# A change to a kernel

A Trainium2 kernel in raw Bass. Each change is traced through the code before it is run; then its result is given, and at the end why.

## The inputs

From the reference program:

~~~python
kernel_name = 'mk_flamingo_gated_d1_seqx_r8_3ce19a'
~~~

The reference program's inputs, by name, type and shape:

~~~text
x: float32 [64, 64, 128]
ctx_1024: float32 [64, 64, 128]
mask_Bx1xS2_if1: int32 [64, 1, 64]
g_xattn: float32 [1]
g_ffn: float32 [1]
L0_xattn_Wq: float32 [128, 128]
L0_xattn_bq: float32 [128]
L0_xattn_Wk: float32 [128, 128]
L0_xattn_bk: float32 [128]
L0_xattn_Wv: float32 [128, 128]
L0_xattn_bv: float32 [128]
L0_xattn_Wo: float32 [128, 128]
L0_xattn_bo: float32 [128]
L0_ffn_W1: float32 [8, 128, 512]
L0_ffn_b1: float32 [8, 512]
L0_ffn_W2: float32 [8, 512, 128]
L0_ffn_b2: float32 [8, 128]
L0_ffn_Wr: float32 [128, 8]
L0_ffn_br: float32 [8]
~~~

## The kernel

This version passes the check below. Parts that the changes do not touch are left out, as marked.

~~~python
import math
from contextlib import ExitStack
import numpy as np
import concourse.bass as bass
from concourse import mybir
F32 = mybir.dt.float32
F16 = mybir.dt.float16
I32 = mybir.dt.int32
ALU = mybir.AluOpType
ACT = mybir.ActivationFunctionType
AX = mybir.AxisListType
PE_ENGINE, SP_ENGINE = mybir.EngineType.PE, mybir.EngineType.SP
P = 128
B, S, D = 64, 64, 128
H, HD = 16, 8
T = B * S // P
NE, FF = 8, 512
FC = FF // P
NS = T + NE - 1
NA = 4
STK = 32
ROW_MASK = 25
MASKED = -60000.0
SCALE = 1.0 / math.sqrt(HD)
EPS = 1e-5
OUT_OF_RANGE = 8192
RING = 4
GOT = 20
W_SCALE = 64.0
QX = D + NE
ROW = 144
R_LOGIT, R_MEAN, R_VAR, R_STD, R_GATE, R_ID = 128, 136, 137, 138, 139, 140
CAP = 33 * P
SORTED = NE * CAP + P
GRP = 4
CHUNKS = ((0, 4), (4, 8), (8, 16), (16, 24), (24, 32))
GROUPS = ((0, 6), (6, 13), (13, 20), (20, 27), (27, 32))
EARLY = 2
SPLIT = GROUPS[EARLY][1]
N1 = math.ceil((SPLIT * P - NE * (P - 1)) / P)
N2 = NS - N1
PACK = 8
W1N, W2N = math.ceil(N1 / PACK), math.ceil(N2 / PACK)
F0 = SPLIT + 14
STEPS = F0 + NS + 3
FRING = 20
C_ID, C_COS, C_SIN, C_IOTA, C_REV, C_POW, C_EPS, C_OCT, NCF = 0, 128, 136, 144, 184, 192, 193, 194, 202
K_ID, K_TRI, K_ONE, K_EXP, K_SEL, K_BASE, NCH = 0, 128, 256, 384, 1408, 2432, 2440
def constants():
    f = np.zeros((P, NCF), np.float32)
    h = np.zeros((P, NCH), np.float16)
    r = np.arange(P)
    f[:, C_ID:C_ID + P] = np.eye(P)
    half = HD // 2
# ... lines 55 to 59 left out
    f[:, C_COS:C_COS + HD] = np.tile(c, (P // S, 1))
    f[:, C_SIN:C_SIN + HD] = np.tile(s, (P // S, 1))
# ... lines 62 to 80 left out
def wait(eng, sem, n):
    if n > 0:
        eng.wait_ge(sem, n)
def alone(eng, passed):
    eng.sem_inc(passed, 1)
def build(nc, x, ctx_t, mask, g_x, g_f, Wq, bq, Wk, bk, Wv, bv, Wo, bo, W1, W1r, W2, b2, Wr, br,
          x_t, WoN, const_f, const_h, const_i, rows, out):
    stack = ExitStack()
    with stack:
        def sb(name, shape, dt=F32):
            return stack.enter_context(nc.sbuf_tensor(name, shape, dt))
        def sem(name):
            return stack.enter_context(nc.semaphore(name))
# ... lines 94 to 102 left out
        exp_h = ch[:, K_EXP:K_EXP + NE * P].rearrange("p (e n) -> p e n", e=NE)
# ... lines 104 to 126 left out
        tg = sb("tg", [P, 2])
        warm = sb("warm", [P, 2])
        mask_i = sb("mask_i", [P, T], I32)
        mask_f = sb("mask_f", [P, T])
        mask_s = sb("mask_s", [P, T])
        mask_b = sb("mask_b", [P, T])
        br_bc = sb("br_bc", [P, NE])
        w1_f = sb("w1_f", [P, 2, FF])
        w1_h = sb("w1_h", [P, NE, FF], F16)
        w1_l = sb("w1_l", [P, NE, FF], F16)
        w2_f = sb("w2_f", [P, NE, FC, D])
        w1_r = sb("w1_r", [P, 2, FF])
        b2_f = sb("b2_f", [P, D])
        b2_h = sb("b2_h", [P, D], F16)
        x_all = sb("x_all", [P, T, ROW])
        x_int = x_all[:, :, :].bitcast(I32)
        xt_all = sb("xt_all", [P, T, P])
        ct_all = sb("ct_all", [P, T, P])
        st6 = sb("st6", [P, 2, 6])
        mv = sb("mv", [P, T, 2])
        rvar = sb("rvar", [P, T, 1])
        rstd = sb("rstd", [P, T, 1])
        qk = sb("qk", [P, 2, 2 * D])
        rot = sb("rot", [P, 2, 2 * D])
        rot_s = sb("rot_s", [P, 2, 2 * D])
        WIN = 2 * H * STK + 8
        stk = sb("stk", [P, 2, WIN], F16)
        kT = sb("kT", [P, 2, NA, P], F16)
# ... lines 155 to 170 left out
        gate = sb("gate", [P, T])
# ... lines 172 to 192 left out
        off_f = sb("off_f", [1, 2, NS])
        off_i = sb("off_i", [1, NS], I32)
        blank = sb("blank", [P, ROW])
        blank_i = blank[:, :].bitcast(I32)
        got = sb("got", [P, GOT, ROW])
        got_i = got[:, :, :].bitcast(I32)
        z = sb("z", [P, 2, D])
        gT = sb("gT", [P, 2, 2, P], F16)
        hT = sb("hT", [P, 2, FC, P])
        fin = sb("fin", [P, FRING, D])
        ps = [stack.enter_context(nc.psum_tensor(f"ps{i}", [P, 1024], F32)) for i in range(4)]
        bank = [ps[i // 2][:, 512 * (i % 2):512 * (i % 2) + 512] for i in range(8)]
        ps_st = ps[0]
        ps_s = ps[1]
        ps_onT = bank[4][:, 0:P]
        ps_op = bank[4][:, P:P + QX]
        ps_rank = bank[4][:, 272:272 + 8 * NE]
        ps_end = bank[4][:, 344:344 + NE]
        ps_stk = bank[5].bitcast(F16)
# ... lines 212 to 241 left out
        (g_var, g_std, g_step, g_dif, g_exp, g_oh, g_sum, g_rank, g_dest, g_gate, g_end, g_endi, g_off, g_te, g_read) = (
            sem(n) for n in (
                "route_var_eps", "route_rstd", "route_step", "route_differences", "route_exp", "route_onehot",
                "route_counted", "route_ranks", "route_places", "route_gates", "route_ends", "route_ends_copied",
                "tile_offsets", "tile_experts", "route_ranks_read"))
        r_logit, r_first, r_dest = (sem(n) for n in ("route_logit_steps", "route_first_steps", "route_place_steps"))
        g_sent = [sem("early_rows_scattered"), sem("late_rows_scattered")]
        g_fill = sem("blank_rows_stored")
        sp_passed, pool_passed, act_passed = sem("sp_passed"), sem("pool_passed"), sem("act_passed")
        f_z, f_T, f_hi, f_lo, f_h, f_gelu, f_y, f_fin = (sem(n) for n in (
            "ffn_normalised", "ffn_transposed", "ffn_hi", "ffn_lo", "ffn_hidden", "ffn_gelu", "ffn_y", "ffn_final"))
        f_got = [sem(f"ffn_pair_loaded{i}") for i in range(GOT // 2)]
        f_st = [sem(f"ffn_pair_scattered{i}") for i in range(FRING // 2)]
        ct_d = ctx_t.rearrange("d (t n) -> d t n", n=P)
        xt_d = x_t.rearrange("d (t n) -> d t n", n=P)
        x_d = x.rearrange("b s d -> (b s) d").rearrange("(t p) d -> p t d", p=P)
        out_d = out.rearrange("b s d -> (b s) d")
        vec = lambda a: a.rearrange("(o n) -> o n", o=1)
        def chunk_of(t):
            return next(c for c, (a, b) in enumerate(CHUNKS) if a <= t < b)
        def heads(a, first, n):
            return a[:, first:first + n * STK].rearrange("p (h r) -> p h r", r=STK)
        def q_stack(par):
            return heads(stk[:, par, :], 0, H)
        def k_stack(par):
            return heads(stk[:, par, :], H * STK + 8, H)
        def over_h(a, n):
            return a.rearrange("p (o d) -> p o d", o=1).broadcast_to([P, n, HD])
        def pipeline(step):
            for i in range(STEPS):
                step(i)
        def live(t):
            return 0 <= t < T
        def tile(u):
            return 0 <= u < NS
        def t_bank(u):
            return 6 if u < 4 else 6 + u % 2
        def y_bank(u):
            return 5 if u < 4 else (5, 0)[u % 2]
        def pair(u):
            return (u + N1 % 2) // 2
        def pair_count(u, ring):
            return 16 * sum(1 for v in range(NS) if pair(v) % ring == pair(u) % ring and pair(v) <= pair(u))
        def out_step(u):
            return F0 + 5 + u // 2 if u < 3 else min(max(SCATTER_AT) - 2 + u, STEPS - 1)
        def used(which, u):
            return max((v + 1 for v in range(u) if which(v) == which(u)), default=0)
        def sum_at(g):
            return (GROUPS[g][0] if g < len(GROUPS) else T) + g
        def oh_at(g):
            return slice(sum_at(g) + 1, sum_at(g + 1))
        GROUP_AT = {b - 1 + 6: g for g, (a, b) in enumerate(GROUPS)}
        STATS_AT = {i: (4 + 2 * i, 5 + 2 * i) if i < 4 else (i + 8,) for i in range(T - 8)}
        RSTD_AT = {1: 1, 3: 2, 7: 3, 11: 4, 15: 5, 19: 6, 23: 7}
        SCATTER_AT = {**{i: 1 for i in (*range(15, 21), *range(22, 32))}, 32: 4, 36: 3, 37: 2, 38: 2, 41: 3, 42: 2}
        EXPERT_AT = {4 + 3 * e: e for e in range(NE)}
        block = stack.enter_context(nc.Block())
        @block.sync
        def _(sp):
            sp.dma_start(wq_t[:, :], Wq).then_inc(s_wq, 16)
            sp.dma_start(wr_n[:, :], Wr).then_inc(s_wr, 16)
            a, b = CHUNKS[0]
            sp.dma_start(x_all[:, a:b, 0:D], x_d[:, a:b, :]).then_inc(s_x[0], 16)
            sp.dma_start(wk_t[:, :], Wk).then_inc(s_wkv, 16)
            sp.dma_start(mask_i[:, :], mask).then_inc(s_mk, 16)
# ... lines 307 to 311 left out
            a, b = CHUNKS[1]
            sp.dma_start(x_all[:, a:b, 0:D], x_d[:, a:b, :]).then_inc(s_x[1], 16)
            sp.dma_start(wo_t[:, :], Wo).then_inc(s_vo, 16)
            sp.dma_start(wo_n[:, :], WoN).then_inc(s_vo, 16)
# ... lines 316 to 322 left out
            def rows_of(c):
                a, b = CHUNKS[c]
                sp.dma_start(x_all[:, a:b, 0:D], x_d[:, a:b, :]).then_inc(s_x[c], 16)
            def columns_of(c):
                a, b = CHUNKS[c]
                sp.dma_start(xt_all[:, a:b, :], xt_d[:, a:b, :]).then_inc(s_xt[c], 16)
            def context_of(c):
                a, b = CHUNKS[c]
                sp.dma_start(ct_all[:, a:b, :], ct_d[:, a:b, :]).then_inc(s_xt[c], 16)
            def step(i):
                t = i - 1
                if live(t):
                    s, par = t % RING, t % 2
                    sp.wait_ge(kT_ev, t + 1)
                    alone(sp, sp_passed)
                    if t < RING:
                        sp.wait_ge(s_kz if t < 2 else s_kz2, 1)
                        alone(sp, sp_passed)
                    wait(sp, st_done, t - RING + 1)
                    alone(sp, sp_passed)
                    for g in range(4):
                        r = slice(STK * g, STK * g + STK)
                        sp.dma_start(kbd[r, s, g // 2, :, g % 2, :],
                                     kT[r, par, :, :].rearrange("p a (b k) -> p (a b) k", b=2)).then_inc(kbd_ld[s], 16)
                if i in (3, 9, 15):
                    columns_of(2 + (i - 3) // 6)
                if i in (5, 11, 17):
                    context_of(2 + (i - 5) // 6)
                if i in (6, 12):
                    rows_of(3 + (i - 6) // 6)
                if i == 2:
                    sp.dma_start(ids[:, :], const_i).then_inc(s_ids, 16)
                if i == 14:
                    sp.wait_ge(s_zb, 1)
                    alone(sp, sp_passed)
                    for r in (0, 32):
                        sp.dma_start(b2_f[r:r + NE, :], b2).then_inc(s_bld, 16)
                if i in EXPERT_AT:
                    e = EXPERT_AT[i]
                    wait(sp, s_w1lo, e - 1)
                    alone(sp, sp_passed)
                    sp.dma_start(w1_f[:, e % 2, :], W1[e, :, :]).then_inc(s_w1ld[e % 2], 16)
                    sp.dma_start(w1_r[:, e % 2, :], W1r[e, :, :]).then_inc(s_w1ld[e % 2], 16)
                    sp.dma_start(w2_f[:, e, :, :], W2[e, :, :].rearrange("(c p) d -> p c d", p=P)).then_inc(s_w2ld, 16)
            pipeline(step)
            def row_tile(t, slot, offset):
                wait(sp, f_fin, t - GOT + 1)
                alone(sp, sp_passed)
                if t >= GOT:
                    u = t - GOT
                    sp.wait_ge(f_st[pair(u) % (FRING // 2)], pair_count(u, FRING // 2))
                    alone(sp, sp_passed)
                sp.dma_start(got[:, slot, :], rows[bass.ds(offset, P), :]).then_inc(f_got[pair(t) % (GOT // 2)], 16)
            def offsets(t, b):
                return nc.values_load_multi_w_load_instructions(
                    off_i[0:1, t:min(t + 8, b)], engines=[SP_ENGINE], min_val=0, max_val=SORTED - P,
                    skip_runtime_bounds_check_because="a tile starts in the region of its expert or on the last blank rows")[1]
            def row_tiles(a, b, offs):
                for t in range(a, b):
                    if t > a and (t - a) % 8 == 0:
                        offs = offsets(t, b)
                    row_tile(t, t % GOT, offs[(t - a) % 8])
# ... lines 385 to 412 left out
            def rstd_of(c):
                ts = slice(c * GRP, (c + 1) * GRP)
                pool.wait_ge(rv1, c + 1)
                pool.tensor_tensor(rstd[:, ts, :], rvar[:, ts, :],
                                   cf[:, C_POW:C_POW + 1].rearrange("p (o n) -> p o n", o=1).broadcast_to([P, GRP, 1]),
                                   ALU.pow).then_inc(rs1, 1)
            def rstd2_of(g):
                a, b = GROUPS[g]
                pool.wait_ge(g_var, g + 1)
                pool.tensor_tensor(x_all[:, a:b, R_STD:R_STD + 1], rvar2[:, a:b, :],
                                   cf[:, C_POW:C_POW + 1].rearrange("p (o n) -> p o n", o=1).broadcast_to([P, b - a, 1]),
                                   ALU.pow).then_inc(g_std, 1)
            rstd_of(0)
            sent = [0]
            def scatter():
                t = sent[0]
                g = next(n for n, (a, b) in enumerate(GROUPS) if a <= t < b)
                pool.wait_ge(g_dest, g + 1)
                pool.wait_ge(g_gate, g + 1)
                alone(pool, pool_passed)
                pool.indirect_dma_start(
                    out=rows, out_offset=bass.IndirectOffsetOnAxis(ap=dest_i[:, t:t + 1], axis=0),
                    in_=x_all[:, t, :], in_offset=None,
                    bounds_check=SORTED - 1, oob_is_err=False).then_inc(g_sent[t >= SPLIT], 16)
                sent[0] += 1
            def step(i):
                t = i - 1
                if live(t):
                    par = t % 2
                    pool.wait_ge(hi_done, 2 * t + 2)
                    wait(pool, stk_done, t - 1)
                    f = rot[:, par, :].rearrange("p (h d) -> p h d", d=HD)
                    win = heads(stk[:, par, :], 0, 2 * H)
                    pool.tensor_tensor(win[:, :, 16:24], f, win[:, :, 8:16], ALU.subtract).then_inc(lo_done, 1)
                for _ in range(SCATTER_AT.get(i, 0)):
                    scatter()
                t = i
                if live(t):
                    par = t % 2
                    pool.wait_ge(qe_ev, t + 1)
                    pool.wait_ge(k_ev, t + 1)
                    wait(pool, hi_done, 2 * t - 2)
                    wait(pool, lo_done, t - 1)
                    f = qk[:, par, :].rearrange("p (h d) -> p h d", d=HD)
                    swapped = qk[:, par, :].rearrange("p (c two) -> p c two", two=2)[:, :, ::-1]
                    sin_p = sin_t.rearrange("p (o c two) -> p o c two", o=1, two=2).broadcast_to([P, 2 * H, HD // 2, 2])
                    pool.tensor_tensor(rot[:, par, :].rearrange("p (h d) -> p h d", d=HD), f, over_h(cos_t, 2 * H),
                                       ALU.mult).then_inc(rope1, 1)
                    pool.tensor_tensor(rot_s[:, par, :].rearrange("p (h c two) -> p h c two", c=HD // 2, two=2),
                                       qk[:, par, :].rearrange("p (h c two) -> p h c two", c=HD // 2, two=2)[:, :, :, ::-1],
                                       sin_p, ALU.mult).then_inc(rope2, 1)
                    pool.wait_ge(rope2, t + 1)
                    pool.tensor_tensor(rot[:, par, :], rot[:, par, :], rot_s[:, par, :], ALU.add).then_inc(rope_done, 1)
                if i in RSTD_AT:
                    rstd_of(RSTD_AT[i])
                if i in GROUP_AT:
                    rstd2_of(GROUP_AT[i])
                if i == 4:
                    pool.memset(blank[:, :], 0.0).then_inc(s_blank, 1)
                    pool.wait_ge(s_blank, 1)
                    pool.memset(blank_i[:, R_ID:R_ID + 1], OUT_OF_RANGE).then_inc(s_blank, 1)
                    pool.memset(x_all[:, :, R_ID:ROW], 0.0).then_inc(s_idc, 1)
                for u in range(NS):
                    if out_step(u) != i:
                        continue
                    pool.wait_ge(f_fin, u + 1)
                    alone(pool, pool_passed)
                    pool.indirect_dma_start(
                        out=out_d, out_offset=bass.IndirectOffsetOnAxis(ap=got_i[:, u % GOT, R_ID:R_ID + 1], axis=0),
                        in_=fin[:, u % FRING, :], in_offset=None,
                        bounds_check=B * S - 1, oob_is_err=False).then_inc(f_st[pair(u) % (FRING // 2)], 16)
# ... lines 484 to 487 left out
        def _(act):
# ... lines 489 to 499 left out
            def step(i):
# ... lines 501 to 546 left out
                if live(t):
# ... lines 548 to 552 left out
                    for b in range(2):
                        for hh in range(2):
                            act.activation(vx[64 * hh:64 * hh + 64, s, b, :, 16 * hh:16 * hh + HD],
                                           v_ps[64 * b:64 * b + 64, :, hh, :], ACT.Copy).then_inc(v_ev, 1)
                t = i - 5
                if live(t):
                    act.wait_ge(onT_done, t + 1)
                    wait(act, op_done, t - 1)
                    act.activation(onT[:, t % 2, :], ps_onT, ACT.Copy).then_inc(onT_ev, 1)
                if i - 2 in EXPERT_AT:
                    e = EXPERT_AT[i - 2]
                    act.wait_ge(s_w1c, e + 1)
                    act.activation(w1_h[:, e, :], w1_f[:, e % 2, :], ACT.Copy, scale=W_SCALE).then_inc(s_w1hi, 1)
                if i - 2 in GROUP_AT:
                    g = GROUP_AT[i - 2]
                    a, b = GROUPS[g]
                    act.wait_ge(g_dif, g + 1)
                    act.activation(lexp[:, a:b, :], ldif[:, a:b, :], ACT.Exp).then_inc(g_exp, 1)
                u = i - F0 - 1
                if tile(u):
                    act.wait_ge(f_h, u + 1)
                    wait(act, f_y, u - 1)
                    act.activation(hT[:, u % 2, :, :].rearrange("p c n -> p (c n)"), bank[2 + u % 2], ACT.Gelu,
                                   scale=1.0 / W_SCALE).then_inc(f_gelu, 1)
            pipeline(step)
        @block.tensor
        def _(pe):
            pe.wait_ge(s_wq, 16)
            pe.wait_ge(s_wr, 16)
            pe.wait_ge(s_avg, 1)
            pe.matmul(bank[0][:, 0:D], avg[:, :], wq_t[:, :], start=True, stop=True)
            pe.matmul(bank[0][:, D:QX], avg[:, :], wr_n[:, :], start=True, stop=True).then_inc(s_means, 1)
            def rank_of(g):
                a, b = GROUPS[g]
# ... lines 587 to 597 left out
                if g in (EARLY, len(GROUPS) - 1):
                    mm = pe.matmul(ps_end, ones_h, oh[:, sum_at(g + 1), :], start=True, stop=True)
                mm.then_inc(g_rank, 1)
            experts, words = {}, {}
            def expert_numbers(u):
                if u in (0, N1):
                    a, b = (0, W1N) if u < N1 else (W1N, W1N + W2N)
                    pe.wait_ge(g_te, 1 if u < N1 else 2)
                    words.update(enumerate(nc.values_load_multi_w_load_instructions(
                        te_w[0:1, a:b], engines=[PE_ENGINE], min_val=0, max_val=8 ** PACK - 1,
                        skip_runtime_bounds_check_because="eight digits of 0 to 7, each a sum of seven comparisons")[1]))
                v = u if u < N1 else u - N1
                experts[u] = pe.snap((words[v // PACK] >> (3 * (v % PACK))) & 7)
            def rows_transposed(u):
                if u == 0:
                    pe.wait_ge(s_w1lo, NE)
                    pe.wait_ge(s_w2ld, 16 * NE)
                    pe.wait_ge(s_bh, 3)
                    pe.wait_ge(v_ev, 4 * T)
                if u == 5:
                    pe.wait_ge(on_done, T)
                pe.wait_ge(f_z, u + 1)
                if u < 6:
                    wait(pe, f_lo, used(t_bank, u))
                pe.transpose(bank[t_bank(u)][:, 0:P], z[:, u % 2, :], ident).then_inc(f_T, 1)
            def first_layer(u):
                e, par = experts[u], u % 2
# ... lines 625 to 627 left out
                for c in range(FC):
# ... lines 629 to 632 left out
                    pe.matmul(o, w_h, gT[:, par, 1, :], start=False, stop=False)
                    mm = pe.matmul(o, w_l, gT[:, par, 0, :], start=False, stop=True)
                mm.then_inc(f_h, 1)
            def second_layer(u):
                e, par = experts.pop(u), u % 2
                if u == 0:
                    pe.wait_ge(mxT_ev, T)
                if u == 5:
                    pe.wait_ge(p_rdy, T)
                pe.wait_ge(f_gelu, u + 1)
                if u < 6 or u == NS - 1:
                    wait(pe, f_fin, used(y_bank, u))
                o = bank[y_bank(u)][:, 0:D]
                one = exp_h[:, bass.ds(e, 1), :].rearrange("p o n -> p (o n)")
                pe.matmul(o, one, b2_h[:, :], start=True, stop=False)
                for c in range(FC):
                    mm = pe.matmul(o, hT[:, par, c, :], w2_f[:, bass.ds(e, 1), c, :].rearrange("p o n -> p (o n)"),
                                   start=False, stop=(c == FC - 1))
                mm.then_inc(f_y, 1)
            def step(i):
                t = i
                if live(t):
                    par = t % 2
                    if t == 0:
                        pe.wait_ge(s_wc, 3)
                        pe.wait_ge(s_ks, 1)
                        pe.wait_ge(s_bq, 2)
                        pe.wait_ge(s_const, 16)
# ... lines 661 to 666 left out
                    pe.matmul(ps_kv, ct_all[:, t, :], wkv[:, :], start=True, stop=False)
                    pe.matmul(ps_kv[:, 0:D], pick, bk_h[:, :], start=False, stop=True).then_inc(qkv_done, 1)
                t = i - 1
                if live(t):
# ... lines 671 to 722 left out
                if live(t):
# ... lines 724 to 728 left out
                    for j in range(8):
                        pe.matmul(ps_st[:, P * j:P * j + P], sel_h[:, j, :], mxT[:, par, :], start=True, stop=False)
                        for b in range(2):
                            c = P * j + S * b
                            mm = pe.matmul(ps_st[:, c:c + S],
                                           kbd[:, s, j % 2, 2 * (j // 2) + b, :, :].rearrange("p h k -> p (h k)"),
                                           qT[:, s, j // 2, S * b:S * b + S], start=False, stop=(b == 1))
                    mm.then_inc(st_done, 1)
                if i - 2 in GROUP_AT:
                    if live(i - 5):
                        pe.wait_ge(onT_ev, i - 4)
                    else:
                        pe.wait_ge(x2_done, T)
                    rank_of(GROUP_AT[i - 2])
                t = i - 5
                if live(t):
                    pe.wait_ge(onT_ev, t + 1)
                    pe.matmul(ps_op, pick, c_h[:, :], start=True, stop=False)
                    pe.matmul(ps_op, onT[:, t % 2, :], wo_x[:, :], start=False, stop=True).then_inc(op_done, 1)
                if tile(i - F0):
                    expert_numbers(i - F0)
                if tile(i - F0 - 2):
                    second_layer(i - F0 - 2)
                t = i - 2
                if live(t):
                    pe.wait_ge(mx_done, t + 1)
                    pe.wait_ge(qT_ev, min(T, t + 2))
                    wait(pe, mxT_ev, t)
                    pe.transpose(ps_mx, mx[:, t % 2, :], ident_h).then_inc(mxT_done, 1)
                if i == 4:
                    pe.wait_ge(s_prep, 5)
                    pe.wait_ge(s_wow, 2)
                    pe.wait_ge(s_idw, 1)
                    pe.matmul(bank[4][:, P:P + QX], c_bc[:, :], id_wr[:, :], start=True, stop=True).then_inc(s_c, 1)
            pipeline(step)
        @block.vector
        def _(dve):
# ... lines 766 to 774 left out
            def stats_of(t):
                if t == CHUNKS[chunk_of(t)][0]:
                    dve.wait_ge(s_x[chunk_of(t)], 16)
                dve.bn_stats(st6[:, t % 2, :], x_all[:, t, 0:D]).then_inc(bn_s, 1)
                dve.wait_ge(bn_s, t + 1)
                dve.bn_aggr(mv[:, t, :], st6[:, t % 2, :]).then_inc(bn_a, 1)
                if t % GRP == GRP - 1:
                    dve.wait_ge(bn_a, t + 1)
                    ts = slice(t + 1 - GRP, t + 1)
                    dve.tensor_scalar(rvar[:, ts, :], mv[:, ts, 1:2], EPS, None, ALU.add).then_inc(rv1, 1)
# ... lines 785 to 791 left out
            dve.tensor_tensor(wqx[:, D:QX], wr_n[:, :], bank[0][:, D:QX], ALU.subtract).then_inc(s_wc, 1)
            dve.tensor_tensor(id_wr[:, P:QX], wr_n[:, :], bank[0][:, D:QX], ALU.subtract).then_inc(s_wc, 1)
            dve.wait_ge(s_kb, 32)
            up, low = slice(0, 64), slice(32, 64)
            dve.tensor_scalar(bk_h[up, :], bk_f[up, :], W_SCALE, None, ALU.mult).then_inc(s_bq, 1)
            dve.wait_ge(s_bq, 1)
            dve.scalar_tensor_tensor(out=bk_h[low, :], in0=bk_f[low, :], scalar=W_SCALE, in1=bk_h[low, :],
                                     op0=ALU.mult, op1=ALU.subtract).then_inc(s_bq, 1)
            dve.wait_ge(s_mk, 16)
            dve.tensor_copy(mask_f[:, :], mask_i[:, :]).then_inc(s_mn, 1)
            dve.wait_ge(s_mn, 1)
            dve.tensor_scalar(mask_f[:, :], mask_f[:, :], 0.0, None, ALU.not_equal).then_inc(s_mn, 1)
            dve.wait_ge(s_mn, 2)
            dve.tensor_scalar(mask_b[:, :], mask_f[:, :], 1.0, -MASKED, ALU.subtract, ALU.mult).then_inc(s_mb, 1)
            dve.tensor_scalar(mask_s[:, :], mask_f[:, :], 1.0 / W_SCALE, None, ALU.mult).then_inc(s_mb, 1)
            def output_bias():
                dve.wait_ge(s_cf, 16)
                dve.wait_ge(s_vo, 64)
                dve.tensor_copy(id_wr[:, 0:P], ident).then_inc(s_idw, 1)
                dve.tensor_tensor(c_tmp[:, :], wo_n[:, :], bv_bc[:, :], ALU.mult).then_inc(s_prep, 1)
                dve.wait_ge(s_prep, 1)
                dve.tensor_reduce(c_col[:, 0:1], c_tmp[:, :], AX.X, ALU.add).then_inc(s_prep, 1)
                dve.wait_ge(s_prep, 2)
                dve.tensor_scalar(c_col[:, 1:2], c_col[:, 0:1], bo_col[:, :], None, ALU.add).then_inc(s_prep, 1)
                dve.wait_ge(s_prep, 3)
                dve.wait_ge(s_tg, 1)
                dve.tensor_scalar(c_col[:, 2:3], c_col[:, 1:2], tg[:, 0:1], None, ALU.mult).then_inc(s_prep, 1)
                dve.wait_ge(s_prep, 4)
                dve.tensor_scalar(c_bc[:, :], ones_h, c_col[:, 2:3], None, ALU.mult).then_inc(s_prep, 1)
                dve.tensor_scalar(wo_x[:, 0:D], wo_t[:, :], tg[:, 0:1], None, ALU.mult).then_inc(s_wow, 1)
                dve.wait_ge(s_wox, 1)
                dve.tensor_scalar(wo_x[:, D:QX], bank[4][:, 0:NE], tg[:, 0:1], None, ALU.mult).then_inc(s_wow, 1)
            def output_bias_halves():
                dve.wait_ge(s_c, 1)
                dve.wait_ge(s_cz, 1)
                dve.tensor_copy(c_h[up, :], bank[4][up, P:P + QX]).then_inc(s_cs, 1)
                dve.wait_ge(s_cs, 1)
                dve.tensor_tensor(c_h[low, :], bank[4][low, P:P + QX], c_h[low, :], ALU.subtract).then_inc(s_cs, 1)
            def expert_biases():
                dve.wait_ge(s_bld, 32)
                dve.tensor_copy(b2_h[:, :], b2_f[:, :]).then_inc(s_bh, 1)
                dve.wait_ge(s_bh, 1)
                lo = slice(32, 32 + NE)
                dve.tensor_tensor(b2_h[lo, :], b2_f[lo, :], b2_h[lo, :], ALU.subtract).then_inc(s_bh, 1)
                dve.memset(z[:, :, D - 1:D], 1.0).then_inc(s_bh, 1)
            steps = [0]
            def then(ins):
                steps[0] += 1
                ins.then_inc(g_step, 1)
                dve.wait_ge(g_step, steps[0])
            def over_e(a, n):
                return a.rearrange("p (t o) -> p t o", o=1).broadcast_to([P, n, NE])
            def over_t(a, n):
                return a.rearrange("p (o e) -> p o e", o=1).broadcast_to([P, n, NE])
            def group(g):
                a, b = GROUPS[g]
                return slice(a, b), b - a
            def route_var(g):
                ts, n = group(g)
                dve.wait_ge(bn2_a, GROUPS[g][1])
                dve.tensor_scalar(rvar2[:, ts, :], x_all[:, ts, R_VAR:R_VAR + 1], EPS, None, ALU.add).then_inc(g_var, 1)
            def route_scaled(g):
                ts, n = group(g)
                dve.wait_ge(g_std, g + 1)
                dve.tensor_tensor(logit[:, ts, :], x_all[:, ts, R_LOGIT:R_LOGIT + NE],
                                  x_all[:, ts, R_STD:R_STD + 1].broadcast_to([P, n, NE]), ALU.mult).then_inc(r_logit, 1)
            def route_logits(g):
                ts, n = group(g)
                if g == 0:
                    dve.wait_ge(s_late, 48)
                    dve.wait_ge(s_cf, 16)
                dve.wait_ge(r_logit, 3 * g + 1)
                dve.tensor_tensor(logit[:, ts, :], logit[:, ts, :], over_t(br_bc[:, :], n), ALU.add).then_inc(r_logit, 1)
            def route_max(g):
                ts, n = group(g)
                dve.wait_ge(r_logit, 3 * g + 2)
                dve.tensor_reduce(lmax[:, ts], logit[:, ts, :], AX.X, ALU.max).then_inc(r_logit, 1)
            def route_dif(g):
                ts, n = group(g)
                dve.wait_ge(r_logit, 3 * g + 3)
                dve.tensor_tensor(ldif[:, ts, :], logit[:, ts, :], over_e(lmax[:, ts], n), ALU.subtract).then_inc(g_dif, 1)
            def route_cand(g):
                ts, n = group(g)
                dve.wait_ge(g_dif, g + 1)
                dve.scalar_tensor_tensor(out=cand[:, ts, :], in0=ldif[:, ts, :], scalar=0.0,
                                         in1=over_t(cf[:, C_REV:C_REV + NE], n), op0=ALU.is_ge, op1=ALU.mult
                                         ).then_inc(r_first, 1)
            def route_first(g):
                ts, n = group(g)
                dve.wait_ge(r_first, 2 * g + 1)
                dve.tensor_reduce(cmax[:, ts], cand[:, ts, :], AX.X, ALU.max).then_inc(r_first, 1)
            def route_onehot(g):
                ts, n = group(g)
                dve.wait_ge(r_first, 2 * g + 2)
                dve.tensor_tensor(oh[:, oh_at(g), :], cand[:, ts, :], over_e(cmax[:, ts], n), ALU.is_equal).then_inc(g_oh, 1)
            def route_count(g):
                dve.wait_ge(g_oh, g + 1)
                wait(dve, g_sum, g)
                with nc.allow_low_precision(reason="whole numbers up to 33 * 8 + 32"):
                    dve.tensor_reduce(oh[:, sum_at(g + 1), :], oh[:, sum_at(g):sum_at(g + 1), :].rearrange("p t e -> p e t"),
                                      AX.X, ALU.add).then_inc(g_sum, 1)
            def route_place(g):
                ts, n = group(g)
                dve.wait_ge(g_rank, g + 1)
                if g in (EARLY, len(GROUPS) - 1):
                    k = int(g > EARLY)
                    dve.tensor_copy(end_f[:, k, :], ps_end).then_inc(g_end, 1)
                    if k == 1:
                        dve.tensor_copy(end_i[:, :], ps_end).then_inc(g_endi, 1)
                dve.tensor_tensor(place[:, ts, :], ps_rank[:, 0:n * NE].rearrange("p (t e) -> p t e", e=NE),
                                  oh[:, oh_at(g), :], ALU.mult).then_inc(g_read, 1)
            def route_dest(g):
                ts, n = group(g)
                dve.wait_ge(g_read, g + 1)
                with nc.allow_low_precision(reason="a row number, one whole number and seven zeros"):
                    dve.tensor_reduce(dest_i[:, ts], place[:, ts, :], AX.X, ALU.add).then_inc(g_dest, 1)
            def route_sum(g):
                ts, n = group(g)
                dve.wait_ge(g_exp, g + 1)
                dve.tensor_reduce(lsum[:, ts], lexp[:, ts, :], AX.X, ALU.add).then_inc(r_dest, 1)
            def route_recip(g):
                ts, n = group(g)
                dve.wait_ge(r_dest, 2 * g + 1)
                dve.reciprocal(gate[:, ts], lsum[:, ts]).then_inc(r_dest, 1)
            def route_gates(g):
                ts, n = group(g)
                dve.wait_ge(r_dest, 2 * g + 2)
                dve.tensor_scalar(x_all[:, ts, R_GATE], gate[:, ts], tg[:, 1:2], None, ALU.mult).then_inc(g_gate, 1)
            def prefix_sums(k):
                for n in range(3):
                    d = 1 << n
                    p, q = base[:, k, n % 2, :], base[:, k, 1 - n % 2, :]
                    then(dve.tensor_tensor(q[:, 4:4 + NE], p[:, 4:4 + NE], p[:, 4 - d:4 - d + NE], ALU.add))
            def tile_counts(k):
                dve.wait_ge(g_end, k + 1)
                then(dve.scalar_tensor_tensor(out=n_f[:, :], in0=base_h, scalar=-float(P), in1=end_f[:, k, :],
                                              op0=ALU.mult, op1=ALU.add))
                then(dve.tensor_scalar(n_i[:, k, 0, :], n_f[:, :], float(k * (P - 1)), None, ALU.add))
                then(dve.tensor_scalar(n_i[:, k, 1, :], n_i[:, k, 0, :], 7, None, ALU.arith_shift_right))
                then(dve.tensor_copy(full[:, k, :], n_i[:, k, 1, :]))
            def tile_starts(k):
                if k == 0:
                    dve.tensor_copy(base[:, k, 0, 5:4 + NE], full[:, k, 0:NE - 1])
                    then(dve.tensor_scalar(jump[:, k, :], full[:, k, 0:NE - 1], -float(P), float(CAP), ALU.mult, ALU.add))
                else:
                    dve.tensor_tensor(base[:, k, 0, 5:4 + NE], full[:, k, 0:NE - 1], done[:, 0:NE - 1], ALU.subtract)
                    then(dve.scalar_tensor_tensor(out=jump[:, k, :], in0=full[:, k, 0:NE - 1], scalar=-float(P),
                                                  in1=room[:, :], op0=ALU.mult, op1=ALU.add))
                prefix_sums(k)
            def og(a, n):
                return a.rearrange("p (o n) -> p o n", o=1).broadcast_to([1, n, NE - 1])
            def table_span(k):
                a, b = ((0, N1), (N1, NS))[k]
                wa = (0, W1N)[k]
                n = b - a
                return n, slice(a, b), slice(wa * PACK, wa * PACK + n)
            def tile_starts_compared(k):
                n, ts, tc = table_span(k)
                then(dve.tensor_tensor(te_c[:, tc, :],
                                       cf[0:1, C_IOTA:C_IOTA + n].rearrange("p (n o) -> p n o", o=1).broadcast_to([1, n, NE - 1]),
                                       og(base[0:1, k, 1, 5:4 + NE], n), ALU.is_ge))
                then(dve.tensor_tensor(off_c[:, ts, :], te_c[:, tc, :], og(jump[0:1, k, :], n), ALU.mult))
            def tile_offsets(k):
                n, ts, tc = table_span(k)
                then(dve.tensor_reduce(off_f[:, 0, ts], off_c[:, ts, :], AX.X, ALU.add))
                if k == 0:
                    dve.scalar_tensor_tensor(out=off_i[:, ts], in0=cf[0:1, C_IOTA:C_IOTA + n], scalar=float(P),
                                             in1=off_f[:, 0, ts], op0=ALU.mult, op1=ALU.add).then_inc(g_off, 1)
                else:
                    then(dve.tensor_tensor(off_f[:, 1, ts], first[:, ts], off_f[:, 0, ts], ALU.add))
                    dve.tensor_scalar(off_i[:, ts], off_f[:, 1, ts], end_f[0:1, k, NE - 1:NE], None, ALU.min).then_inc(g_off, 1)
            def tile_experts(k):
                wa, wb = ((0, W1N), (W1N, W1N + W2N))[k]
                nw = wb - wa
                then(dve.tensor_tensor(te_q[:, wa:wb, :, :],
                                       te_c[:, wa * PACK:wb * PACK, :].rearrange("p (w j) e -> p w j e", j=PACK),
                                       cf[0:1, C_OCT:C_OCT + PACK].rearrange("p (w j e) -> p w j e", w=1, e=1
                                                                             ).broadcast_to([1, nw, PACK, NE - 1]), ALU.mult))
                with nc.allow_low_precision(reason="whole numbers below 8 ** 8"):
                    dve.tensor_reduce(te_w[:, wa:wb], te_q[:, wa:wb, :, :].rearrange("p w j e -> p w (j e)"), AX.X, ALU.add
                                      ).then_inc(g_te, 1)
            def tiles_begun():
                then(dve.tensor_scalar(started[:, 0:NE], base[:, 0, 1, 4:4 + NE], float(N1), None, ALU.min))
                then(dve.tensor_tensor(done[:, :], started[:, 1:NE + 1], started[:, 0:NE], ALU.subtract))
                dve.tensor_scalar(room[:, :], done[:, 1:NE], float(P), float(CAP), ALU.mult, ALU.add)
                then(dve.tensor_scalar(first[:, N1:NS], cf[0:1, C_IOTA:C_IOTA + N2], done[0:1, 0:1], float(P), ALU.add, ALU.mult))
            def step(i):
                before, after, third = (GROUP_AT.get(i - n) for n in (1, 2, 3))
                u = i - F0
                if tile(u):
                    s = u % GOT
                    dve.wait_ge(f_got[pair(u) % (GOT // 2)], pair_count(u, GOT // 2))
                    wait(dve, f_T, u - 1)
                    dve.tensor_scalar(z[:, u % 2, 0:D - 1], got[:, s, 0:D - 1], got[:, s, R_MEAN:R_MEAN + 1],
                                      got[:, s, R_STD:R_STD + 1], ALU.subtract, ALU.mult).then_inc(f_z, 1)
                u = i - F0 - 1
                if tile(u):
                    dve.wait_ge(f_hi, u + 1)
                    wait(dve, f_h, u - 1)
                    dve.tensor_tensor(gT[:, u % 2, 1, :], bank[t_bank(u)][:, 0:P], gT[:, u % 2, 0, :], ALU.subtract
                                      ).then_inc(f_lo, 1)
                t = i - 5
                if live(t):
                    dve.wait_ge(pv_done, t + 1)
                    wait(dve, on_done, t - 1)
                    o_ps = ps_o.rearrange("p (h c) -> p h c", c=16)
                    dve.reciprocal(rden[:, t % 2, :], o_ps[:, :, HD]).then_inc(rden_done, 1)
                    dve.wait_ge(rden_done, t + 1)
                    wait(dve, onT_done, t - 1)
                    dve.tensor_tensor(on[:, t % 2, :].rearrange("p (h d) -> p h d", d=HD), o_ps[:, :, 0:HD],
                                      rden[:, t % 2, :].rearrange("p (h o) -> p h o", o=1).broadcast_to([P, H, HD]),
                                      ALU.mult).then_inc(on_done, 1)
                t = i
                if live(t):
# ... lines 1006 to 1010 left out
                    dve.scalar_tensor_tensor(out=qk[:, t % 2, 0:D], in0=ps_q, scalar=rstd[:, t, :], in1=bq_bc[:, :],
                                             op0=ALU.mult, op1=ALU.add).then_inc(qe_ev, 1)
                if i - 2 in EXPERT_AT:
                    e = EXPERT_AT[i - 2]
                    dve.wait_ge(s_w1ld[e % 2], 32 * (e // 2 + 1))
                    dve.tensor_tensor(w1_f[:, e % 2, :], w1_f[:, e % 2, :], w1_r[:, e % 2, :], ALU.subtract).then_inc(s_w1c, 1)
                if i - 3 in EXPERT_AT:
                    e = EXPERT_AT[i - 3]
# ... lines 1019 to 1087 left out
                if i == 8:
                    dve.wait_ge(s_ids, 16)
                    dve.wait_ge(s_idc, 1)
                    dve.tensor_copy(x_int[:, :, R_ID], ids[:, :]).then_inc(s_idc, 1)
                    dve.wait_ge(s_const2, 16)
                    dve.tensor_copy(oh[:, 0, :], base_h).then_inc(s_oh0, 1)
# ... lines 1094 to 1107 left out
                    tile_counts(1)
                if i == last + 1:
                    tile_starts(1)
                if i == last + 2:
                    tile_starts_compared(1)
                if i == last + 3:
                    tile_offsets(1)
                if i == last + 4:
                    tile_experts(1)
                u = i - F0 - 3
                if tile(u):
                    s = u % FRING
                    dve.wait_ge(f_y, u + 1)
                    if u >= FRING:
                        v = u - FRING
                        dve.wait_ge(f_st[pair(v) % (FRING // 2)], pair_count(v, FRING // 2))
                    dve.scalar_tensor_tensor(out=fin[:, s, :], in0=bank[y_bank(u)][:, 0:D],
                                             scalar=got[:, u % GOT, R_GATE:R_GATE + 1], in1=got[:, u % GOT, 0:D],
                                             op0=ALU.mult, op1=ALU.add).then_inc(f_fin, 1)
            pipeline(step)
_INS = ['x', 'ctx_1024', 'mask_Bx1xS2_if1', 'g_xattn', 'g_ffn', 'L0_xattn_Wq', 'L0_xattn_bq', 'L0_xattn_Wk',
        'L0_xattn_bk', 'L0_xattn_Wv', 'L0_xattn_bv', 'L0_xattn_Wo', 'L0_xattn_bo', 'W1_rows', 'W1_last_row',
        'L0_ffn_W2', 'L0_ffn_b2', 'L0_ffn_Wr', 'L0_ffn_br']
def kernel(**inputs):
    from concourse import bacc
    from concourse.bass_utils import run_bass_kernel_spmd
    nc = bacc.Bacc("TRN2", target_bir_lowering=False, num_devices=1)
# ... lines 1135 to 1145 left out
    for name in _INS + ["x_t", "WoN"] + list(tables):
        a = np.ascontiguousarray(laid[name] if name in laid else inputs[name])
        arrays[f"in_{name}"] = a
        args.append(nc.dram_tensor(f"in_{name}", a.shape, mybir.dt.from_np(a.dtype), kind="ExternalInput").ap())
    rows = nc.dram_tensor("rows", (SORTED, ROW), F32, kind="Internal").ap()
    out = nc.dram_tensor("out_0", (B, S, D), F32, kind="ExternalOutput").ap()
# ... lines 1152 to 1155 left out
~~~

## The check

Each version is built for the chip and then run in the instruction-level simulator with its race detector on. The run must end, and the outputs must be finite and agree with the reference within bounds. A version can fail by a data race, a semaphore race, a deadlock, NaN or inf, wrong values, a read of memory that it has not written, or a refusal by the build. The simulator fills memory that was never written with NaN and refuses most reads of bytes that still belong to an earlier tile. The race detector takes semaphore waits and drains, with what follows from them, as order. Queue order serves between TensorE's matmuls and transposes, except in the row-tile case below; on another engine it does not order a compute instruction's write after an earlier compute instruction's read, whatever the distance. It also counts as data races, when nothing orders them, two engines on one PSUM bank and 32-partition quadrant, reads included; two matmuls from different row tiles of one tiling mode into one bank and quadrant; and two Pool instructions in which different Q7 cores both read or both write the same 16 partitions, the cores being counted from each operand's start partition. A wait on an engine's compute instruction covers its earlier compute instructions. Most reads of SBUF or PSUM bytes last written under another tensor's name are refused, padding included.

## Change 1, to the kernel above

~~~diff
--- before.py
+++ after.py
@@ -29,7 +29,7 @@
 W_SCALE = 64.0
 QX = D + NE
 ROW = 144
-R_LOGIT, R_MEAN, R_VAR, R_STD, R_GATE, R_ID = 128, 136, 137, 138, 139, 140
+R_LOGIT, R_MEAN, R_VAR, R_STD, R_GATE, R_GATE_S, R_ID = 128, 136, 137, 138, 139, 140, 141
 CAP = 33 * P
 SORTED = NE * CAP + P
 GRP = 4
@@ -42,7 +42,10 @@
 PACK = 8
 W1N, W2N = math.ceil(N1 / PACK), math.ceil(N2 / PACK)
 F0 = SPLIT + 14
-STEPS = F0 + NS + 3
+STEPS = F0 + NS + 4
+HALVED = 15
+SPLIT2_AT = {F0 + 9 + e: e for e in range(NE)}
+HRING = 3
 FRING = 20
 C_ID, C_COS, C_SIN, C_IOTA, C_REV, C_POW, C_EPS, C_OCT, NCF = 0, 128, 136, 144, 184, 192, 193, 194, 202
 K_ID, K_TRI, K_ONE, K_EXP, K_SEL, K_BASE, NCH = 0, 128, 256, 384, 1408, 2432, 2440
@@ -136,12 +139,16 @@
         w1_l = sb("w1_l", [P, NE, FF], F16)
         w2_f = sb("w2_f", [P, NE, FC, D])
         w1_r = sb("w1_r", [P, 2, FF])
+        tg_s = sb("tg_s", [P, 2])
+        b2_s = sb("b2_s", [P, D], F16)
         b2_f = sb("b2_f", [P, D])
         b2_h = sb("b2_h", [P, D], F16)
         x_all = sb("x_all", [P, T, ROW])
         x_int = x_all[:, :, :].bitcast(I32)
         xt_all = sb("xt_all", [P, T, P])
         ct_all = sb("ct_all", [P, T, P])
+        w2_halves = xt_all[:, :, :].rearrange("p t n -> p (t n)").bitcast(F16).rearrange("p (w e c d) -> p w e c d", w=2, e=NE, c=FC)
+        w2_h, w2_l = w2_halves[:, 0], w2_halves[:, 1]
         st6 = sb("st6", [P, 2, 6])
         mv = sb("mv", [P, T, 2])
         rvar = sb("rvar", [P, T, 1])
@@ -199,6 +206,8 @@
         z = sb("z", [P, 2, D])
         gT = sb("gT", [P, 2, 2, P], F16)
         hT = sb("hT", [P, 2, FC, P])
+        hT_h = sb("hT_h", [P, HRING, FC, P], F16)
+        hT_l = sb("hT_l", [P, HRING, FC, P], F16)
         fin = sb("fin", [P, FRING, D])
         ps = [stack.enter_context(nc.psum_tensor(f"ps{i}", [P, 1024], F32)) for i in range(4)]
         bank = [ps[i // 2][:, 512 * (i % 2):512 * (i % 2) + 512] for i in range(8)]
@@ -250,6 +259,8 @@
         sp_passed, pool_passed, act_passed = sem("sp_passed"), sem("pool_passed"), sem("act_passed")
         f_z, f_T, f_hi, f_lo, f_h, f_gelu, f_y, f_fin = (sem(n) for n in (
             "ffn_normalised", "ffn_transposed", "ffn_hi", "ffn_lo", "ffn_hidden", "ffn_gelu", "ffn_y", "ffn_final"))
+        f_hlo, s_w2hi, s_w2lo, s_tgs, s_bs = (sem(n) for n in (
+            "ffn_hidden_lo", "w2_hi_made", "w2_lo_made", "scaled_gates_ready", "scaled_expert_biases"))
         f_got = [sem(f"ffn_pair_loaded{i}") for i in range(GOT // 2)]
         f_st = [sem(f"ffn_pair_scattered{i}") for i in range(FRING // 2)]
         ct_d = ctx_t.rearrange("d (t n) -> d t n", n=P)
@@ -284,6 +295,8 @@
             return 16 * sum(1 for v in range(NS) if pair(v) % ring == pair(u) % ring and pair(v) <= pair(u))
         def out_step(u):
             return F0 + 5 + u // 2 if u < 3 else min(max(SCATTER_AT) - 2 + u, STEPS - 1)
+        def gelu_count(u):
+            return u + 1 + max(0, u + 1 - HALVED)
         def used(which, u):
             return max((v + 1 for v in range(u) if which(v) == which(u)), default=0)
         def sum_at(g):
@@ -571,9 +584,20 @@
                 u = i - F0 - 1
                 if tile(u):
                     act.wait_ge(f_h, u + 1)
-                    wait(act, f_y, u - 1)
+                    if u >= HALVED:
+                        wait(act, f_y, u - HRING + 1)
+                        act.activation(hT_h[:, u % HRING, :, :].rearrange("p c n -> p (c n)"), bank[2 + u % 2], ACT.Gelu,
+                                       scale=1.0 / W_SCALE).then_inc(f_gelu, 1)
+                    if u >= HALVED + 2:
+                        act.wait_ge(f_hlo, u - HALVED - 1)
+                    else:
+                        wait(act, f_y, u - 1)
                     act.activation(hT[:, u % 2, :, :].rearrange("p c n -> p (c n)"), bank[2 + u % 2], ACT.Gelu,
                                    scale=1.0 / W_SCALE).then_inc(f_gelu, 1)
+                if i in SPLIT2_AT:
+                    e = SPLIT2_AT[i]
+                    act.activation(w2_h[:, e, :, :].rearrange("p c d -> p (c d)"), w2_f[:, e, :, :].rearrange("p c d -> p (c d)"),
+                                   ACT.Copy, scale=W_SCALE).then_inc(s_w2hi, 1)
             pipeline(step)
         @block.tensor
         def _(pe):
@@ -639,7 +663,7 @@
                     pe.wait_ge(mxT_ev, T)
                 if u == 5:
                     pe.wait_ge(p_rdy, T)
-                pe.wait_ge(f_gelu, u + 1)
+                pe.wait_ge(f_gelu, gelu_count(u))
                 if u < 6 or u == NS - 1:
                     wait(pe, f_fin, used(y_bank, u))
                 o = bank[y_bank(u)][:, 0:D]
@@ -648,6 +672,23 @@
                 for c in range(FC):
                     mm = pe.matmul(o, hT[:, par, c, :], w2_f[:, bass.ds(e, 1), c, :].rearrange("p o n -> p (o n)"),
                                    start=False, stop=(c == FC - 1))
+                mm.then_inc(f_y, 1)
+            def second_layer_halved(u):
+                e, r = experts.pop(u), u % HRING
+                if u == HALVED:
+                    pe.wait_ge(s_w2lo, NE)
+                    pe.wait_ge(s_bs, 1)
+                pe.wait_ge(f_hlo, u - HALVED + 1)
+                if u >= NS - 3:
+                    wait(pe, f_fin, used(y_bank, u))
+                o = bank[y_bank(u)][:, 0:D]
+                pe.matmul(o, exp_h[:, bass.ds(e, 1), :].rearrange("p o n -> p (o n)"), b2_s[:, :], start=True, stop=False)
+                for c in range(FC):
+                    w_h = w2_h[:, bass.ds(e, 1), c, :].rearrange("p o n -> p (o n)")
+                    w_l = w2_l[:, bass.ds(e, 1), c, :].rearrange("p o n -> p (o n)")
+                    pe.matmul(o, hT_h[:, r, c, :], w_h, start=False, stop=False)
+                    pe.matmul(o, hT_h[:, r, c, :], w_l, start=False, stop=False)
+                    mm = pe.matmul(o, hT_l[:, r, c, :], w_h, start=False, stop=(c == FC - 1))
                 mm.then_inc(f_y, 1)
             def step(i):
                 t = i
@@ -747,8 +788,10 @@
                     pe.matmul(ps_op, onT[:, t % 2, :], wo_x[:, :], start=False, stop=True).then_inc(op_done, 1)
                 if tile(i - F0):
                     expert_numbers(i - F0)
-                if tile(i - F0 - 2):
+                if 0 <= i - F0 - 2 < HALVED:
                     second_layer(i - F0 - 2)
+                if HALVED <= i - F0 - 3 < NS:
+                    second_layer_halved(i - F0 - 3)
                 t = i - 2
                 if live(t):
                     pe.wait_ge(mx_done, t + 1)
@@ -817,6 +860,8 @@
                 dve.wait_ge(s_tg, 1)
                 dve.tensor_scalar(c_col[:, 2:3], c_col[:, 1:2], tg[:, 0:1], None, ALU.mult).then_inc(s_prep, 1)
                 dve.wait_ge(s_prep, 4)
+                dve.tensor_copy(tg_s[:, 0:1], tg[:, 1:2]).then_inc(s_tgs, 1)
+                dve.tensor_scalar(tg_s[:, 1:2], tg[:, 1:2], 1.0 / W_SCALE, None, ALU.mult).then_inc(s_tgs, 1)
                 dve.tensor_scalar(c_bc[:, :], ones_h, c_col[:, 2:3], None, ALU.mult).then_inc(s_prep, 1)
                 dve.tensor_scalar(wo_x[:, 0:D], wo_t[:, :], tg[:, 0:1], None, ALU.mult).then_inc(s_wow, 1)
                 dve.wait_ge(s_wox, 1)
@@ -834,6 +879,8 @@
                 lo = slice(32, 32 + NE)
                 dve.tensor_tensor(b2_h[lo, :], b2_f[lo, :], b2_h[lo, :], ALU.subtract).then_inc(s_bh, 1)
                 dve.memset(z[:, :, D - 1:D], 1.0).then_inc(s_bh, 1)
+                dve.wait_ge(s_bh, 2)
+                dve.tensor_scalar(b2_s[:, :], b2_h[:, :], W_SCALE, None, ALU.mult).then_inc(s_bs, 1)
             steps = [0]
             def then(ins):
                 steps[0] += 1
@@ -916,7 +963,10 @@
             def route_gates(g):
                 ts, n = group(g)
                 dve.wait_ge(r_dest, 2 * g + 2)
-                dve.tensor_scalar(x_all[:, ts, R_GATE], gate[:, ts], tg[:, 1:2], None, ALU.mult).then_inc(g_gate, 1)
+                if g == 0:
+                    dve.wait_ge(s_tgs, 2)
+                dve.tensor_tensor(x_all[:, ts, R_GATE:R_GATE_S + 1], gate[:, ts].rearrange("p (t o) -> p t o", o=1).broadcast_to([P, n, 2]),
+                                  tg_s[:, :].rearrange("p (o c) -> p o c", o=1).broadcast_to([P, n, 2]), ALU.mult).then_inc(g_gate, 1)
             def prefix_sums(k):
                 for n in range(3):
                     d = 1 << n
@@ -990,6 +1040,19 @@
                     wait(dve, f_h, u - 1)
                     dve.tensor_tensor(gT[:, u % 2, 1, :], bank[t_bank(u)][:, 0:P], gT[:, u % 2, 0, :], ALU.subtract
                                       ).then_inc(f_lo, 1)
+                u = i - F0 - 2
+                if HALVED <= u < NS:
+                    dve.wait_ge(f_gelu, gelu_count(u))
+                    dve.tensor_tensor(hT_l[:, u % HRING, :, :].rearrange("p c n -> p (c n)"),
+                                      hT[:, u % 2, :, :].rearrange("p c n -> p (c n)"),
+                                      hT_h[:, u % HRING, :, :].rearrange("p c n -> p (c n)"), ALU.subtract).then_inc(f_hlo, 1)
+                if i - 1 in SPLIT2_AT:
+                    e = SPLIT2_AT[i - 1]
+                    dve.wait_ge(s_w2hi, e + 1)
+                    dve.scalar_tensor_tensor(out=w2_l[:, e, :, :].rearrange("p c d -> p (c d)"),
+                                             in0=w2_f[:, e, :, :].rearrange("p c d -> p (c d)"), scalar=W_SCALE,
+                                             in1=w2_h[:, e, :, :].rearrange("p c d -> p (c d)"),
+                                             op0=ALU.mult, op1=ALU.subtract).then_inc(s_w2lo, 1)
                 t = i - 5
                 if live(t):
                     dve.wait_ge(pv_done, t + 1)
@@ -1114,15 +1177,16 @@
                     tile_offsets(1)
                 if i == last + 4:
                     tile_experts(1)
-                u = i - F0 - 3
-                if tile(u):
+                u = i - F0 - 3 if i - F0 - 3 < HALVED else i - F0 - 4
+                if tile(u) and (u < HALVED) == (i - F0 - 3 < HALVED):
                     s = u % FRING
                     dve.wait_ge(f_y, u + 1)
                     if u >= FRING:
                         v = u - FRING
                         dve.wait_ge(f_st[pair(v) % (FRING // 2)], pair_count(v, FRING // 2))
+                    r_gate = R_GATE_S if u >= HALVED else R_GATE
                     dve.scalar_tensor_tensor(out=fin[:, s, :], in0=bank[y_bank(u)][:, 0:D],
-                                             scalar=got[:, u % GOT, R_GATE:R_GATE + 1], in1=got[:, u % GOT, 0:D],
+                                             scalar=got[:, u % GOT, r_gate:r_gate + 1], in1=got[:, u % GOT, 0:D],
                                              op0=ALU.mult, op1=ALU.add).then_inc(f_fin, 1)
             pipeline(step)
 _INS = ['x', 'ctx_1024', 'mask_Bx1xS2_if1', 'g_xattn', 'g_ffn', 'L0_xattn_Wq', 'L0_xattn_bq', 'L0_xattn_Wk',
~~~

### Trace

1. The diff, hunk by hunk.
- Constants: R_GATE_S=140 is new and R_ID moves to 141. STEPS grows by 1. HALVED=15, SPLIT2_AT and HRING=3 are new.
- SBUF: tg_s, b2_s, hT_h and hT_l are new, and w2_h/w2_l are views of xt_all.
- Semaphores: f_hlo, s_w2hi, s_w2lo, s_tgs, s_bs. New helper: gelu_count.
- ACT: two Gelus per tile from tile 15 on, plus w2_h copies.
- PE: second_layer stops at tile 14, and second_layer_halved runs one step later.
- DVE: tg_s, b2_s, a two-column gate, hT_l, w2_l, and fin one step later from tile 15.

2. Numbers. SPLIT=20, so F0=34. NS=39 and STEPS=77, with last step 76. The last fin is at i=F0+38+4=76, inside the loop. SPLIT2_AT covers 43..50.

3. Row layout. Are all 144 columns still written before the scatter? The Pool memset covers 141:144, ids go to 141, and route_gates writes 139:141. The scatter waits `g_gate` and `g_dest`. In `blank`, the whole row is zeroed before the id column is set. The output scatter reads `got_i[..., R_ID:R_ID+1]`, which moves with the constant. The memset and the gate write touch disjoint columns. Every column has a writer.

4. route_gates operands. The output is [P,n,2]. `gate` is viewed [P,n,1] and broadcast to [P,n,2]; tg_s is viewed [P,1,2] and broadcast. All are SBUF operands starting at partition 0, so the shapes agree. tg_s has both columns written with `s_tgs`, and g==0 waits for 2. The reads of tg follow `dve.wait_ge(s_tg, 1)`. The ACT instruction that writes tg is left out, so whether that count covers column 1 cannot be read. The call site of output_bias is left out too, but PE needs its s_prep=5 at i=4, well before route_gates(0).

5. Aliasing of xt_all. Size: 32*128 fp32 is 8192 fp16 elements, and 2*8*4*128=8192. The view carries the same tensor name. Is anything still reading xt_all when ACT writes at i=43? Its reader in the printed flow is the query projection, through t=31. In step 43 ACT has waited f_h>=9 (u=8). PE is in order and completes matmuls in program order, so f_h 9 lies after the reads of step 31, and after the s_xt waits on the loads. DVE writes w2_l after `s_w2hi`, so the same chain covers it. ACT's read of w2_f needs the W2 load: PE waited `s_w2ld, 16*NE` before tile 0, and f_h carries that on.

6. w2 halves to their consumer. ACT makes e=0..7 at 43..50 and DVE at 44..51. PE first needs them for tile 15, at step F0+18=52, with `pe.wait_ge(s_w2lo, NE)`. w2_h is covered because each DVE low half waited s_w2hi. There is no cycle: ACT's step 43 needs PE's step 43, which needs DVE's step 43.

7. hT ring (2 slots). Tile 15 waits f_y>=14, so tile 13 is done. Tile 16 waits f_y>=15, so tile 14 is done. Tile 17 waits f_hlo>=1, which is DVE's read of tile 15. Tile 38 waits f_hlo>=22, which is tile 36. From tile 15 PE no longer reads hT, so DVE is its only reader. Closed.

8. hT_h and hT_l rings (3 slots). Tile 18 reuses slot 0 and ACT waits f_y>=16, so PE is done with tile 15. DVE's own read of hT_h for tile 15 precedes f_hlo=1, which PE waited for. DVE overwrites hT_l slot 0 for tile 18 after f_gelu>=gelu_count(18)=23, and both Gelus of tile 18 come after ACT's f_y wait. PE reads both halves after f_hlo>=u-14, and DVE had waited the full f_gelu. These reuses are ordered.

9. Can first_layer overwrite the hidden bank while the second Gelu reads it? Tile 17 writes bank 3, and tile 15's two Gelus finish at f_gelu=17. first_layer's waits are left out. Had they kept a count of u-1=16, that would admit the bank after only one Gelu. Another path exists. DVE makes gT low for tile 17 at step F0+18, and at step F0+17 it ran hT_l for tile 15 with `dve.wait_ge(f_gelu, gelu_count(u))`, which is 17. f_lo=18 therefore implies both Gelus are done. first_layer reads `gT[:, par, 1, :]` and so must have f_lo>=u+1 for its own data; rows_transposed dropping its f_lo wait from u=6 rests on that too. Tile 38 follows the same pattern: hT_l(36) at step F0+38 and gT low(38) at F0+39. The suspicion does not hold, provided that f_lo wait is in the omitted lines.

10. f_gelu values. gelu_count(14)=15, (15)=17, (38)=63. ACT issues 39+24=63 in total. One engine increments, in order.

11. Output bank reuse. second_layer_halved(u) needs fin(u-2), since banks 5 and 0 alternate. In PE's step F0+u+3, rows_transposed(u+3) waits f_z of that tile. Its place within the step is left out; if it precedes the second layer, DVE has finished step F0+u+2, and with it the fin of tile u-2. The same placement would order the old code's unwaited tiles 6 to 36: second_layer(u) at F0+u+2 with f_z of u+2, after fin(u-2) at F0+u+1. For u>=36=NS-3 no such transposition exists, and the code waits f_fin>=u-1 explicitly. Tile 35 has rows_transposed(38), so the boundary is exact.

12. Transition. PE runs tile 14 at F0+16, nothing at F0+17, and tile 15 at F0+18. DVE runs fin 14 at F0+17. At F0+18, u=14 but (14<15) is compared with (15<15), so it skips. At F0+19 comes fin 15. No tile is lost or doubled, and experts.pop runs once each.

13. Deadlock. ACT for tile u (step F0+u+1) needs f_hlo of u-2 (DVE F0+u) and f_y of u-3 (PE F0+u). PE there needs f_hlo of u-3 (DVE F0+u-1). Each of these edges points to an earlier step. Pool waits f_fin(u) at 40+u against DVE's 38+u. For u=37 and 38 it runs at step 76, in order, after DVE's steps 75 and 76. The fin ring waits on scatters twenty tiles back, and row loads wait on fin 20 tiles back. No cycle appears.

14. Values. Weights are scaled by 64 and split into two fp16 halves, the activation is split too, and only low*low is dropped. The bias b2_s is 64*b2_h, hi and lo rows alike, after `s_bh>=2`. The result is 64y, and R_GATE_S carries gate/64. Blank rows have 0 there. The magnitudes suit fp16.

15. Legality and space. The new matmuls are fp16 by fp16 into one bank, 128 columns. DVE and ACT write SBUF only, and Pool gets no new PSUM operand. Growth is 3072+3072+256+8 bytes. The total cannot be formed from what is printed. The printed large tensors come to roughly 137 KB of about 208 KiB.

16. Weighing. No fault was followed to a failure. The riskiest new access is the second Gelu's read of bank 2+u%2 against first_layer(u+2). It is closed by `dve.wait_ge(f_gelu, gelu_count(u))` standing one step ahead of the f_lo that first_layer needs. Next is the xt_all overlay, closed by `act.wait_ge(f_h, u + 1)`. Doubt remains only in omitted lines. The forecast is a pass.

Verdict before the run: it passes the check (chance of passing: 85 in 100).

### Result

The version passed the check. It also gave the right result on a Trainium2 chip.

## Why change 1 passed

A near version failed with a data race:

~~~text
PsumBankConflict: PSUM bank conflict (core 0): PE WRITE(ps0) and the earlier DVE READ(ps0) both use PSUM bank 0, partitions 0-31, and nothing orders them: the earlier instruction is DVE instruction #670 and engine PE is only synchronized with DVE instructions through #669.
[cut]
~~~

From that version to this one:

~~~diff
--- before.py
+++ after.py
@@ -680,5 +680,5 @@
                     pe.wait_ge(s_bs, 1)
                 pe.wait_ge(f_hlo, u - HALVED + 1)
-                if u == NS - 1:
+                if u >= NS - 3:
                     wait(pe, f_fin, used(y_bank, u))
                 o = bank[y_bank(u)][:, 0:D]
~~~

The easiest place to break is the end of the output-bank reuse. `y_bank` gives odd tiles from 5 on bank 0, so tile 37 overwrites what DVE's `fin` of tile 35 reads. The halved layer runs one step later than before.

Up to tile 35, PE has passed the `f_z` wait of tile u+3, if `rows_transposed` stands before the second layer in the step (that line is left out); DVE issues that `z` after `fin` of u-2. NS is 39, so no such tile exists from 36 on. `if u >= NS - 3:` therefore makes PE wait `f_fin` for `used(y_bank, u)`: 35, 36 and 37 for tiles 36, 37 and 38.

The near version had `if u == NS - 1:`, which left tile 37 with only `pe.wait_ge(f_hlo, u - HALVED + 1)`. DVE issues `hT_l` of tile 37 in step F0+39, just before `fin` of tile 35 in that step. This matches the message: PE synchronized through #669 and the read at #670, bank 0. The message names no tile; 37 is the likely one.

The deciding rule is the message's: two engines on one bank and quadrant need an order. The Trainium skill's PSUM page makes such an overlap a real collision. Tile 36, on bank 5, is probably also ordered by the `f_lo` of tile 38, but `first_layer`'s wait is left out.

The trace in hindsight. The forecast was right. Step 11 decided it: it found that the implicit order ends when no tile u+3 is left, and closed it with the explicit `f_fin` wait, the line the near version weakens. One detail is false: step 5 places the reader of `xt_all` "in the printed flow", but no printed line reads `xt_all`; the query projection is in left-out lines. Step 11's "the boundary is exact" is stronger than shown: the near run reports bank 0, not tile 36's bank 5, so the wait at 36 may be redundant. Step 16 ranked the second Gelu's read first and did not name this tail wait. Steps 9 and 11 rested on left-out lines (`first_layer`'s waits, the place of `rows_transposed` in the step), step 4 on the unseen writer of `tg`, and step 5 on the unseen reader of `xt_all`. The pass settles those doubts for the checker. The separate chip run gave the right result.

To carry over. When a pipeline stage moves a step later and its PSUM bank reuse is ordered only through a later tile's wait, list the last tiles for which that later tile no longer exists. Check that each has an explicit wait on the bank's reader, a wait on a compute instruction that the reading engine issues after that read, or another order that follows from waits and drains.
